# A change to a kernel

A Trainium2 kernel in raw Bass. Each change is traced through the code before it is run; then its result is given, and at the end why.

## The inputs

From the reference program:

~~~python
kernel_name = 'mk_adaln_d1_jaxref_r8_c681f4'
~~~

The reference program's inputs, by name, type and shape:

~~~text
L0_attn_x: float32 [8, 512, 128]
L0_attn_w_qkv: float32 [384, 128]
L0_attn_w_out: float32 [128, 128]
L0_attn_b_out: float32 [128]
L0_ffn_k0: bool [256, 512]
L0_ffn_k1: bool [512, 512]
L0_ffn_k2: bool [512, 128]
L0_ffn_s0: float32 []
L0_ffn_s1: float32 []
L0_ffn_s2: float32 []
L0_c: float32 [8, 128]
L0_wmod: float32 [128, 768]
~~~

## The kernel

This version passes the check below. Parts that the changes do not touch are left out, as marked.

~~~python
from contextlib import ExitStack
import concourse.bass as bass
from concourse import mybir
F32 = mybir.dt.float32
BF16 = mybir.dt.bfloat16
U8 = mybir.dt.uint8
ALU = mybir.AluOpType
ACT = mybir.ActivationFunctionType
AX_X = mybir.AxisListType.X
P = 128
B = 8
S = 512
D = 128
H = 16
HD = D // H
QUAD = 4
NQ = H // QUAD
TB = S // P
HALF = 2 * S
F = 512
KC = F // P
PARTS = 3
# ... lines 23 to 29 stand in the diff
F_RING = 2
LAG = 2
def before(kinds, n, h):
    return sum(PATHS[m][k] in kinds for m in range(H) for k in range(2) if (m, k) <= (n, h))
N_D = before("D", H, 0)
N_A = before("A", H, 0)
N_V = before("V", H, 0)
# ... lines 37 to 52 stand in the diff
            return ctx.enter_context(nc.sbuf_tensor(name, shape, dt))
        def sem(name):
            return ctx.enter_context(nc.semaphore(name))
        Z = ctx.enter_context(nc.psum_tensor("Z", [P, 2, HALF], F32))
        SA = ctx.enter_context(nc.psum_tensor("SA", [P, 2, S], F32))
        OP = ctx.enter_context(nc.psum_tensor("OP", [P, S], F32))
        MB = ctx.enter_context(nc.psum_tensor("MB", [P, S], F32))
        MB4 = MB[:, :].rearrange("p (t d) -> p t d", t=TB)
        QH = sb("QH", [P, H, S], BF16)
        KH = sb("KH", [P, H, S], BF16)
        prob = sb("prob", [P, P_RING, TB * S])
# ... lines 64 to 68 left out
        SQ = sb("SQ", [P, PARTS, S], BF16)
        SK = sb("SK", [P, PARTS, S], BF16)
        rem = sb("rem", [P, 2, S])
        mx = sb("mx", [P, 2, QUAD * TB])
        ms = sb("ms", [QUAD * TB, P])
        mrem = sb("mrem", [QUAD * TB, P])
        mp = sb("mp", [QUAD * TB, PARTS, P], BF16)
        OT = sb("OT", [P, 2, S])
        num = sb("num", [P, S])
        den = sb("den", [P, S])
        xa = sb("xa", [P, TB, D])
# ... lines 80 to 86 stand in the diff
        h2T = sb("h2T", [P, S])
        hid = [sb("hid0", [P, KC, S]), sb("hid1", [P, KC, S])]
        y = sb("y", [P, TB, D])
        wq = sb("wq", [P, D])
        wk = sb("wk", [P, D])
        wv = sb("wv", [P, D])
        wo = sb("wo", [P, D])
        W0 = sb("W0", [P, F])
# ... lines 95 to 104 stand in the diff
        st2 = sb("st2", [P, TB, 6])
        mv2 = sb("mv2", [P, TB, 2])
        rs2 = sb("rs2", [P, TB])
        epst = sb("epst", [P, 1])
        stage = prob[:, 0, :]
        w_rows = stage[:, 0:4 * D].rearrange("p (k d) -> p k d", k=4)
        wm = stage[:, 512:512 + 6 * D]
        cT = stage[:, 1280:1280 + B]
        csil = stage[:, 1296:1296 + B]
        c_rows = stage[0:B, 1408:1408 + D]
# ... lines 115 to 131 stand in the diff
        s_zv = sem("s_zv")
        s_cv = sem("s_cv")
        s_q1 = sem("s_q1")
        s_cp = sem("s_cp")
        s_ln = sem("s_ln")
        s_p = sem("s_p")
# ... lines 138 to 143 stand in the diff
        s_qk = [sem(f"s_qk{g}") for g in range(NQ)]
        s_ot = sem("s_ot")
# ... lines 146 to 154 stand in the diff
        s_xa = sem("s_xa")
        s_xb = sem("s_xb")
        s_st1 = sem("s_st1")
        s_mv1 = sem("s_mv1")
        s_ln1 = sem("s_ln1")
        s_rs1 = sem("s_rs1")
        s_xn = sem("s_xn")
# ... lines 162 to 171 left out
        def need(eng, s, n):
            if not isinstance(n, int) or n > 0:
                eng.wait_ge(s, n)
# ... lines 175 to 177 left out
        def z_taken(eng, b, n, h):
            kind = PATHS[n][h]
            s, per = {"D": (s_cv, N_D), "A": (s_za, N_A), "V": (s_zv, N_V)}[kind]
            need(eng, s, b * per + before(kind, n, h))
        def cubic_ready(eng, b, n, h):
            if PATHS[n][h] == "D":
# ... lines 184 to 192 stand in the diff
                for b in range(B - 2, B + 2):
                    body(b)
            return run
        def col(i, b):
            return mod[:, i, bass.ds(b, 1)]
# ... lines 198 to 226 stand in the diff
            prev = misc_prev(b, i)
            if prev and not second:
                need(pe, s_taken[prev[0]], prev[1] + 1)
            if name == "hT":
# ... lines 231 to 276 stand in the diff
                if n == H:
                    b, n = b + 1, 0
                if not live(b):
# ... lines 280 to 286 left out
                for t in range(2):
                    k0_ = (2 * h + t) * P
                    mm = nc.tensor.matmul(Z[:, h, t * S:(t + 1) * S], KH[:, n, k0_:k0_ + P], QH[:, n, :],
                                          start=True, stop=True)
                mm.then_inc(s_z, 1)
            def logits(n, qts):
                beta, g = (b, n // QUAD + 2) if n < 8 else (b + 1, n // QUAD - 2)
                if not live(beta):
# ... lines 295 to 306 stand in the diff
                beta, g = (b, q) if q >= 0 else (b - 1, q + NQ)
                if not live(beta):
                    return
# ... lines 310 to 313 left out
                for j in range(QUAD):
                    hh = QUAD * g + j
                    mm = nc.tensor.matmul(OP[32 * j:32 * j + 2 * HD, :], Vq[:, tb, hh, :],
                                          prob[:, hh % P_RING, tb * S:(tb + 1) * S],
                                          start=(tb == 0), stop=(tb == TB - 1), skip_group_check=True)
                mm.then_inc(s_pv, 1)
            for n in range(H):
                logits(n, (0, 1))
# ... lines 322 to 335 stand in the diff
            pe_setup(pe)
# ... lines 337 to 348 stand in the diff
                    return
                need(act, s_z, 2 * H * b + 2 * n + h + 1)
                if PATHS[n][h] == "D":
                    i = before("D", n, h)
# ... lines 353 to 359 left out
            def log_of(n):
                beta, m = (b, n - 1) if n else (b - 1, H - 1)
                if live(beta):
                    cubic_ready(act, beta, m, 0)
                    cubic_ready(act, beta, m, 1)
                    nc.scalar.activation(cub[:, m % F_RING], cub[:, m % F_RING], ACT.Ln, scale=-1.0,
                                         bias=2.0).then_inc(s_ln, 1)
            def exp_of(n):
# ... lines 368 to 395 stand in the diff
                        act.wait_ge(s_gat[g], b * NQ * QUAD * 16)
                    nc.scalar.activation(den[:, :], den[:, :], ACT.Ln).then_inc(s_dln, 1)
                if at(8, 0, b - 1):
                    act.wait_ge(s_dln, b)
                    nc.scalar.activation(den[:, :], den[:, :], ACT.Exp, scale=-1.0).then_inc(s_dinv, 1)
                if at(9, 0, b + 2):
                    act.wait_ge(s_mv1, b + 3)
                    need(act, s_xn, b + 2)
                    nc.scalar.activation(rs1[:, :], mv1[:, :, 1], ACT.Ln, bias=epst[:, 0:1]).then_inc(s_ln1, 1)
                if at(9, 1, b + 2):
                    act.wait_ge(s_ln1, b + 3)
# ... lines 407 to 411 left out
                if at(14, 0, b - 1):
                    act.wait_ge(s_ln2, b)
                    nc.scalar.activation(rs2[:, :], rs2[:, :], ACT.Exp, scale=-0.5).then_inc(s_rs2, 1)
# ... lines 415 to 420 left out
                misc(n, 1)
        @block.scalar
        def _(act):
# ... lines 424 to 473 stand in the diff
                    return
                if PATHS[n][h] == "D":
                    i = before("D", n, h)
                    need(dve, s_sq, b * N_D + i)
                    need(dve, s_p, H * b + n + 1 - F_RING)
                    nc.vector.scalar_tensor_tensor(cub[:, n % F_RING, h, :], sq[:, (i - 1) % 2, :], 3.0, Z[:, h, :],
                                                   ALU.add, ALU.mult).then_inc(s_cv, 1)
# ... lines 481 to 485 left out
            def maxima(n, qts):
                beta, g = (b, n // QUAD + 2) if n < 8 else (b + 1, n // QUAD - 2)
                if not live(beta):
                    return
                j = n % QUAD
# ... lines 491 to 505 stand in the diff
                    .then_inc(s_taken[name], 1)
# ... lines 507 to 528 stand in the diff
                    beta, g = (b, q) if q >= 0 else (b - 1, q + NQ)
                    if live(beta):
                        i = NQ * beta + g
                        dve.wait_ge(s_pv, QUAD * (i + 1))
                        need(dve, s_gat[g % 2], (2 * beta + g // 2) * 2 * QUAD * 16)
                        nc.vector.tensor_copy(OT[:, g % 2, :], OP[:, :]).then_inc(s_ot, 1)
                if at(6, 0, b + 2):
                    dve.wait_ge(s_xa, 16 * (b + 3))
                    for t in range(TB):
                        bn = nc.vector.bn_stats(st1[:, t, :], xa[:, t, :])
                    bn.then_inc(s_st1, 1)
                if at(7, 1, b + 2):
                    dve.wait_ge(s_st1, b + 3)
                    need(dve, s_xn, b + 2)
                    apart(dve, b)
# ... lines 544 to 555 stand in the diff
                    need(dve, s_x1n, b - 1)
                    nc.vector.tensor_tensor(x1[:, :, :], MB4, xb[:, :, :], ALU.add).then_inc(s_taken["x1"], 1)
                if at(11, 0, b - 1):
                    dve.wait_ge(s_taken["x1"], b)
                    for t in range(TB):
                        bn = nc.vector.bn_stats(st2[:, t, :], x1[:, t, :])
                    bn.then_inc(s_st2, 1)
                if at(12, 0, b - 1):
                    dve.wait_ge(s_st2, b)
                    need(dve, s_x1n, b - 1)
                    apart(dve, b)
# ... lines 567 to 583 stand in the diff
                    nc.vector.tensor_tensor(y[:, :, :], MB4, x1k[:, :, :], ALU.add).then_inc(s_taken["y"], 1)
            for n in range(H):
                from_z(n, 0)
# ... lines 587 to 594 stand in the diff
            batches(lambda b: dve_batch(dve, b))(nc.vector)
        def pool_setup(pool):
            nc.gpsimd.memset(ident[:, :], 0.0).then_inc(s_id, 1)
            pool.wait_ge(s_id, 1)
            nc.gpsimd.affine_select(out=ident[:, :], in_=ident[:, :], compare_op=ALU.not_equal, fill=1.0, base=0,
# ... lines 600 to 606 stand in the diff
                    return
                i = before("AV", n, h)
                if PATHS[n][h] == "A":
# ... lines 610 to 614 left out
                nc.gpsimd.tensor_tensor(cc, zz, zz, ALU.mult).then_inc(s_q1, 1)
# ... lines 616 to 620 left out
            def normalise(beta, src, mv, rs, dst, s_rs, s_free, s_done, free):
# ... lines 622 to 624 left out
                for t in range(TB):
                    last = nc.gpsimd.tensor_scalar(dst[:, t, :], src[:, t, :], mv[:, t, 0:1], rs[:, t:t + 1],
                                                   ALU.subtract, ALU.mult)
                last.then_inc(s_done, 1)
            def v_in(beta, g):
                if live(beta):
                    i = NQ * beta + g
                    pool.wait_ge(s_taken["v"], beta + 1)
                    need(pool, s_pv, QUAD * (i + 1 - NQ))
                    apart(pool, beta)
                    hs = slice(QUAD * g, QUAD * (g + 1))
                    nc.gpsimd.tensor_copy(Vq[:, :, hs, 0:HD], Vn[:, :, hs, :]).then_inc(s_vq, 1)
# ... lines 637 to 644 stand in the diff
                        nc.gpsimd.tensor_scalar(dst[:, 1, :], rem[:, i, :], 1.0, 0.0, ALU.mult, ALU.add)\
                            .then_inc(s_part2, 1)
# ... lines 647 to 657 stand in the diff
                        pool.wait_ge(s_mp, k + 1)
                        nc.gpsimd.tensor_tensor(mrem[:, :], ms[:, :], mp[:, 0, :], ALU.subtract)\
                            .then_inc(s_mp, 1)
                        pool.wait_ge(s_mp, k + 2)
                        apart(pool, b)
                        nc.gpsimd.tensor_scalar(mp[:, 1, :], mrem[:, :], 1.0, 0.0, ALU.mult, ALU.add).then_inc(s_mp, 1)
                        pool.wait_ge(s_mp, k + 3)
                        nc.gpsimd.tensor_tensor(mp[:, 2, :], mrem[:, :], mp[:, 1, :], ALU.subtract)\
                            .then_inc(s_mp, 1)
                if at(8, 1, b - 1):
# ... lines 668 to 673 stand in the diff
                    pool.wait_ge(s_taken["x1"], b - 1)
                    need(pool, s_taken["y"], b - 2)
                    apart(pool, b)
                    nc.gpsimd.tensor_scalar(x1k[:, :, :], x1[:, :, :], 1.0, 0.0, ALU.mult, ALU.add).then_inc(s_x1k, 1)
# ... lines 678 to 691 left out
        @block.gpsimd
        def _(pool):
# ... lines 694 to 727 stand in the diff
                beta, gg = (b, g + 1) if g < NQ - 1 else (b + 1, 0)
                if live(beta):
                    sp_need(sp, b, s_mp, 4 * (NQ * beta + gg + 1))
# ... lines 731 to 736 stand in the diff
                beta, gg = (b, g - 2) if g >= 2 else (b - 1, g + 2)
# ... lines 738 to 744 stand in the diff
                        sp.dma_start(den[r:r + HD, :], OT[32 * j + HD:32 * j + 2 * HD, gg % 2, :]).then_inc(s_gat[gg % 2], 16)
                if g == 3 and live(b - 2):
                    sp_need(sp, b, s_taken["y"], b - 1)
                    sp.dma_start(out_t[:, bass.ds((b - 2) * TB, TB), :], y[:, :, :]).then_inc(s_out, 16)
        @block.sync
        def _(sp):
            sp_setup(sp)
            batches(lambda b: sp_batch(sp, b))(nc.sync)
            sp.wait_ge(s_out, 16 * B)
# ... lines 754 to 766 left out
        args.append(nc.dram_tensor(name, a.shape, mybir.dt.from_np(a.dtype), kind="ExternalInput").ap())
# ... lines 768 to 771 left out
~~~

## The check

Each version is built for the chip and then run in the instruction-level simulator with its race detector on. The run must end, and the outputs must be finite and agree with the reference within bounds. A version can fail by a data race, a semaphore race, a deadlock, NaN or inf, wrong values, a read of memory that it has not written, or a refusal by the build. The simulator fills memory that was never written with NaN and refuses most reads of bytes that still belong to an earlier tile. The race detector takes semaphore waits and drains, with what follows from them, as order. Queue order serves between TensorE's matmuls and transposes, except in the row-tile case below; on another engine it does not order a compute instruction's write after an earlier compute instruction's read, whatever the distance. It also counts as data races, when nothing orders them, two engines on one PSUM bank and 32-partition quadrant, reads included; two matmuls from different row tiles of one tiling mode into one bank and quadrant; and two Pool instructions in which different Q7 cores both read or both write the same 16 partitions, the cores being counted from each operand's start partition. A wait on an engine's compute instruction covers its earlier compute instructions. Most reads of SBUF or PSUM bytes last written under another tensor's name are refused, padding included.

## Change 1, to the kernel above

~~~diff
--- before.py
+++ after.py
@@ -23,7 +23,7 @@
 NROW = PARTS * PARTS * HD
 MROW = 96
 EPS = 1e-5
-LOADS = 11
+E_DMAS = PARTS + 1
 SCALE = HD ** -0.5
 PATHS = [("D", "D") for n in range(H)]
 P_RING = 8
@@ -37,16 +37,19 @@
 N_P = N_A + N_V
 assert N_D % 2 == 0 and N_P % 2 == 0
 MISC = [
-    (0, 0, "hT", 1), (0, 1, "mT0", 0), (1, 0, "q", 1), (2, 0, "k", 1), (3, 0, "h2T", -2), (3, 1, "l0_0", -2),
-    (4, 0, "l0_1", -2), (4, 1, "mT1", 0), (5, 0, "l0_2", -2), (5, 1, "l0_3", -2), (6, 0, "l1_0", -2),
-    (7, 0, "l1_1", -2), (8, 1, "mT2", 0), (9, 0, "l1_2", -2), (10, 0, "proj", -1), (10, 1, "x1", -1),
-    (11, 0, "l1_3", -2), (12, 0, "v", 1), (12, 1, "mT3", 1), (13, 0, "l2", -2), (14, 0, "y", -2),
+    (0, "hT", 1), (1, "q", 1), (2, "k", 1), (3, "h2T", -2), (4, "l0_0", -2), (5, "l0_1", -2), (6, "l0_2", -2),
+    (7, "l0_3", -2), (8, "l1_0", -2), (9, "l1_1", -2), (10, "x1", -1), (11, "l1_2", -2), (12, "l1_3", -2),
+    (13, "v", 1), (14, "y", -2),
 ]
-LONG = ("l1_0", "l1_1", "l1_2", "l1_3", "l2")
+LONG = ("l1_0", "l1_1", "l1_2", "l1_3", "y")
+STEP = {name: step for step, name, _ in MISC}
 def live(beta):
     return not isinstance(beta, int) or 0 <= beta < B
 def adaln_block(nc, x, w_qkv, w_out, b_out, k0, k1, k2, s0, s1, s2, c, wmod, out):
     x_t = x.rearrange("b (t p) d -> p (b t) d", p=P)
+    parts_q = nc.dram_tensor("parts_q", (NQ, PARTS, QUAD * HD, S), BF16, kind="Internal").ap()
+    parts_k = nc.dram_tensor("parts_k", (NQ, PARTS, QUAD * HD, S), BF16, kind="Internal").ap()
+    gate_rows = nc.dram_tensor("gate_rows", (B, 3 * D), F32, kind="Internal").ap()
     out_t = out.rearrange("b (t p) d -> p (b t) d", p=P)
     with ExitStack() as ctx:
         def sb(name, shape, dt=F32):
@@ -80,7 +83,11 @@
         xn = sb("xn", [P, TB, D])
         hT = sb("hT", [P, S])
         xb = sb("xb", [P, TB, D])
-        z12 = sb("z12", [P, S])
+        woG = sb("woG", [P, D])
+        W2G = sb("W2G", [P, KC, D])
+        gA = sb("gA", [P, 2 * D])
+        gB = sb("gB", [P, D])
+        one = sb("one", [1, P])
         x1 = sb("x1", [P, TB, D])
         x1k = sb("x1k", [P, TB, D])
         x1n = sb("x1n", [P, TB, D])
@@ -95,10 +102,8 @@
         W1 = sb("W1", [P, KC, F])
         W2 = sb("W2", [P, KC, D])
         ident = sb("ident", [P, P])
-        mod = sb("mod", [P, 8, B])
-        gtmp = sb("gtmp", [P, 3, B])
+        mod = sb("mod", [P, 4, B])
         sv = sb("sv", [P, 3])
-        bo = sb("bo", [P, 1])
         st1 = sb("st1", [P, TB, 6])
         mv1 = sb("mv1", [P, TB, 2])
         rs1 = sb("rs1", [P, TB])
@@ -115,17 +120,41 @@
         c_exp = stage[0:B, 1536:1536 + D]
         c_inv = stage[0:B, 1664:1664 + D]
         c_sil = stage[0:B, 1792:1792 + D]
+        side = prob[0:B, 2, :]
+        g_in = side[:, 0:2 * D]
+        g_sign = side[:, 256:256 + 2 * D]
+        g_abs = side[:, 512:512 + 2 * D]
+        g_row = side[:, 768:768 + 3 * D]
+        bo8 = side[:, 1280:1280 + D]
         k_u8 = prob[:, 1, :].bitcast(U8)
         k0u = k_u8[:, 0:2 * F].rearrange("p (a n) -> p a n", a=2)
         k1u = k_u8[:, 1024:1024 + KC * F].rearrange("p (a n) -> p a n", a=KC)
         k2u = k_u8[:, 4096:4096 + KC * D].rearrange("p (a n) -> p a n", a=KC)
-        s_ld = sem("s_ld")
+        ld_c = sem("ld_c")
+        ld_w = sem("ld_w")
+        ld_s = sem("ld_s")
+        ld_k = sem("ld_k")
         s_id = sem("s_id")
         s_apart = sem("s_apart")
-        s_su_pe = sem("s_su_pe")
-        s_su_v = sem("s_su_v")
-        s_su_a = sem("s_su_a")
-        s_su_g = sem("s_su_g")
+        s_eps = sem("s_eps")
+        s_cexp = sem("s_cexp")
+        s_silu = sem("s_silu")
+        s_csT = sem("s_csT")
+        s_csil = sem("s_csil")
+        s_wT = sem("s_wT")
+        s_wcp = sem("s_wcp")
+        s_modp = sem("s_modp")
+        s_mod = sem("s_mod")
+        s_gate = sem("s_gate")
+        s_gw = sem("s_gw")
+        s_sv = sem("s_sv")
+        s_wts = sem("s_wts")
+        s_W0 = sem("s_W0")
+        s_gA = sem("s_gA")
+        s_gB = sem("s_gB")
+        s_wog = sem("s_wog")
+        s_w2g = sem("s_w2g")
+        s_parts = sem("s_parts")
         s_z = sem("s_z")
         s_sq = sem("s_sq")
         s_za = sem("s_za")
@@ -138,6 +167,7 @@
         s_pv = sem("s_pv")
         s_a = sem("s_a")
         s_mx = sem("s_mx")
+        s_mt = sem("s_mt")
         s_ms = sem("s_ms")
         s_mp = sem("s_mp")
         s_mrow = [sem(f"s_mrow{g}") for g in range(NQ)]
@@ -146,9 +176,8 @@
         s_gat = [sem(f"s_gat{g}") for g in range(2)]
         s_vq = sem("s_vq")
         s_one = sem("s_one")
-        s_ones_k = sem("s_ones_k")
-        s_made = {m[2]: sem("made_" + m[2]) for m in MISC}
-        s_taken = {m[2]: sem("taken_" + m[2]) for m in MISC}
+        s_made = {m[1]: sem("made_" + m[1]) for m in MISC}
+        s_taken = {m[1]: sem("taken_" + m[1]) for m in MISC}
         s_part1 = sem("s_part1")
         s_part2 = sem("s_part2")
         s_part3 = sem("s_part3")
@@ -184,9 +213,11 @@
                 need(eng, s_cv, b * N_D + before("D", n, h))
             else:
                 need(eng, s_cp, b * N_P + before("AV", n, h))
+        def quad_before(b, n):
+            return (b, n // QUAD + 1) if n // QUAD < NQ - 1 else (b + 1, 0)
         def batches(body):
             def run(eng):
-                for b in range(-2, 3):
+                for b in range(-1, 3):
                     body(b)
                 with eng.Fori(3, B - 2) as b:
                     body(b)
@@ -198,29 +229,32 @@
         block = ctx.enter_context(nc.Block())
         def pe_setup(pe):
             pe.wait_ge(s_id, 2)
-            pe.wait_ge(s_ld, LOADS * 16)
+            pe.wait_ge(s_silu, 3)
+            nc.tensor.transpose(MB[:, 0:B], c_sil, ident[0:B, 0:B]).then_inc(s_csT, 1)
+            pe.wait_ge(ld_w, 3 * 16)
             for i in range(4):
-                mm = nc.tensor.transpose(MB4[:, i, :], w_rows[:, i, :], ident[:, :])
-            mm.then_inc(s_su_pe, 1)
-            pe.wait_ge(s_su_v, 9)
-            nc.tensor.transpose(MB[:, 0:B], c_sil, ident[0:B, 0:B]).then_inc(s_su_pe, 1)
-            pe.wait_ge(s_su_v, 10)
-            for i in range(6):
-                mm = nc.tensor.matmul(MB[:, 64 + i * B:64 + (i + 1) * B], wm[:, i * D:(i + 1) * D], csil,
+                mm = nc.tensor.transpose(SA[:, 0, i * D:(i + 1) * D], w_rows[:, i, :], ident[:, :])
+            mm.then_inc(s_wT, 1)
+            pe.wait_ge(s_csil, 1)
+            for n, i in enumerate((0, 1, 3, 4)):
+                nc.tensor.matmul(MB[:, 64 + n * B:64 + (n + 1) * B], wm[:, i * D:(i + 1) * D], csil,
+                                 start=True, stop=True)
+            for n, i in enumerate((2, 5)):
+                mm = nc.tensor.matmul(SA[0:B, 1, n * D:(n + 1) * D], csil, wm[:, i * D:(i + 1) * D],
                                       start=True, stop=True)
-            mm.then_inc(s_su_pe, 1)
-            pe.wait_ge(s_su_v, 19)
-            pe.wait_ge(s_one, 3)
-            pe.wait_ge(s_ones_k, 1)
+            mm.then_inc(s_modp, 1)
+            pe.wait_ge(s_mod, 1)
+            pe.wait_ge(s_wcp, 1)
+            pe.wait_ge(s_gate, 1)
         def misc_prev(b, i):
             while True:
                 i, b = (i - 1, b) if i else (len(MISC) - 1, b - 1)
-                if live(b + MISC[i][3]):
-                    return MISC[i][2], b + MISC[i][3]
+                if live(b + MISC[i][2]):
+                    return MISC[i][1], b + MISC[i][2]
                 if isinstance(b, int) and b < -2:
                     return None
         def misc_product(pe, b, i, second=False):
-            _, _, name, off = MISC[i]
+            _, name, off = MISC[i]
             beta = b + off
             if not live(beta):
                 return
@@ -231,46 +265,50 @@
                 pe.wait_ge(s_xn, beta + 1)
                 for t in range(TB):
                     mm = nc.tensor.transpose(MB4[:, t, :], xn[:, t, :], ident[:, :])
-            elif name[:2] == "mT":
-                g = int(name[2])
-                need(pe, s_mx, 64 * beta + 16 * ((g + 1) % NQ if name != "mT3" else 0) + 16)
-                gg = (g + 1) % NQ
-                mm = nc.tensor.transpose(MB[0:QUAD * TB, 0:P], mx[:, gg % 2, :], ident[:, :])
             elif name in "qk":
                 pe.wait_ge(s_taken["hT"], beta + 1)
                 mm = nc.tensor.matmul(MB[:, :], (wq if name == "q" else wk)[:, :], hT[:, :], start=True, stop=True)
             elif name == "v":
                 for t in range(TB):
                     mm = nc.tensor.matmul(MB4[:, t, :], hT[:, t * P:(t + 1) * P], wv[:, :], start=True, stop=True)
-            elif name == "proj":
+            elif name == "x1":
                 pe.wait_ge(s_att, beta + 1)
-                mm = nc.tensor.matmul(MB[:, :], wo[:, :], num[:, :], start=True, stop=True)
-            elif name == "x1":
-                pe.wait_ge(s_taken["proj"], beta + 1)
+                pe.wait_ge(s_wog, beta + 1)
                 for t in range(TB):
-                    mm = nc.tensor.transpose(MB4[:, t, :], z12[:, t * P:(t + 1) * P], ident[:, :])
+                    nc.tensor.matmul(MB4[:, t, :], num[:, t * P:(t + 1) * P], woG[:, :], start=True, stop=False)
+                    mm = nc.tensor.matmul(MB4[:, t, :], one[:, :], gA[0:1, D:2 * D], start=False, stop=True)
             elif name == "h2T":
                 pe.wait_ge(s_x1n, beta + 1)
                 for t in range(TB):
                     mm = nc.tensor.transpose(MB4[:, t, :], x1n[:, t, :], ident[:, :])
             elif name[:2] == "l0":
                 pe.wait_ge(s_taken["h2T"], beta + 1)
+                if isinstance(beta, int) and beta == 0:
+                    pe.wait_ge(s_wts, 2)
+                    pe.wait_ge(s_W0, 2)
                 m = int(name[3])
                 mm = nc.tensor.matmul(MB[:, :], W0[:, m * P:(m + 1) * P], h2T[:, :], start=True, stop=True)
-            elif name in LONG:
-                layer = int(name[1])
+            elif name[:2] == "l1":
                 if not second:
                     for m in range(KC):
-                        pe.wait_ge(s_taken[f"l{layer - 1}_{m}"], beta + 1)
+                        pe.wait_ge(s_taken[f"l0_{m}"], beta + 1)
+                m = int(name[3])
                 for kc in range(KC // 2, KC) if second else range(KC // 2):
-                    w = W2[:, kc, :] if layer == 2 else W1[:, kc, int(name[3]) * P:(int(name[3]) + 1) * P]
-                    mm = nc.tensor.matmul(MB[:, :], w, hid[layer - 1][:, kc, :], start=(kc == 0), stop=(kc == KC - 1))
+                    mm = nc.tensor.matmul(MB[:, :], W1[:, kc, m * P:(m + 1) * P], hid[0][:, kc, :],
+                                          start=(kc == 0), stop=(kc == KC - 1))
                 if not second:
                     return
             elif name == "y":
-                pe.wait_ge(s_taken["l2"], beta + 1)
-                for t in range(TB):
-                    mm = nc.tensor.transpose(MB4[:, t, :], z12[:, t * P:(t + 1) * P], ident[:, :])
+                if not second:
+                    pe.wait_ge(s_w2g, beta + 1)
+                    for m in range(KC):
+                        pe.wait_ge(s_taken[f"l1_{m}"], beta + 1)
+                for t in range(TB // 2, TB) if second else range(TB // 2):
+                    for kc in range(KC):
+                        mm = nc.tensor.matmul(MB4[:, t, :], hid[1][:, kc, t * P:(t + 1) * P], W2G[:, kc, :],
+                                              start=(kc == 0), stop=(kc == KC - 1))
+                if not second:
+                    return
             mm.then_inc(s_made[name], 1)
         def pe_batch(pe, b):
             def scores(b, n, h):
@@ -295,12 +333,21 @@
                     return
                 hh = QUAD * g + n % QUAD
                 if n % QUAD == 0 and qts[0] == 0:
-                    need(pe, s_qk[g], (beta + 1) * 2 * PARTS * PARTS * 16)
+                    need(pe, s_qk[g], (beta + 1) * E_DMAS * 16)
                 for qt in qts:
                     i = 64 * beta + TB * hh + qt
                     need(pe, s_mx, i - 1)
+                    if n % QUAD == 0 and qt == TB - 1:
+                        need(pe, s_ms, NQ * beta + g)
                     nc.tensor.matmul(SA[:, qt % 2, :], QH[0:MROW, hh, qt * P:(qt + 1) * P], KH[0:MROW, hh, :],
                                      start=True, stop=True).then_inc(s_a, 1)
+            def maxima_across(n):
+                beta, g = quad_before(b, n)
+                if n % QUAD or not live(beta):
+                    return
+                follows = n != 8 or live(b + 1)
+                pe.wait_ge(s_mx, TB * H * beta + TB * QUAD * (g + 1) + (2 if follows else 0))
+                nc.tensor.transpose(SA[0:QUAD * TB, 1, 0:P], mx[:, g % 2, :], ident[:, :]).then_inc(s_mt, 1)
             def with_v(n):
                 q = (n - LAG) // QUAD - 1
                 tb = (n - LAG) % QUAD
@@ -322,14 +369,16 @@
                 with_v(n)
                 misc_at(pe, b, n, 0)
                 scores(b, n + 1, 0)
-                logits(n, (2, 3))
+                logits(n, (2,))
+                maxima_across(n)
+                logits(n, (3,))
                 misc_at(pe, b, n, 1)
                 scores(b, n + 1, 1)
         def misc_at(pe, b, n, place):
             for i, m in enumerate(MISC):
-                if m[:2] == (n, place):
+                if m[0] == n and not place:
                     misc_product(pe, b, i)
-                elif place and m[0] == n and m[2] in LONG:
+                elif m[0] == n and m[1] in LONG:
                     misc_product(pe, b, i, second=True)
         @block.tensor
         def _(pe):
@@ -337,12 +386,14 @@
             batches(lambda b: pe_batch(pe, b))(nc.tensor)
         def act_setup(act):
             nc.scalar.preload_act_table_set("natural_log_exp_and_others")
-            act.wait_ge(s_ld, LOADS * 16)
-            nc.scalar.activation(c_exp, c_rows, ACT.Exp, scale=-1.0).then_inc(s_su_a, 1)
-            act.wait_ge(s_su_v, 1)
-            act.wait_ge(s_one, 2)
-            ones = KH[MROW:MROW + PARTS, :, :]
-            nc.scalar.activation(ones, ones, ACT.Identity, bias=1.0).then_inc(s_ones_k, 1)
+            act.wait_ge(ld_c, 16)
+            nc.scalar.activation(c_exp, c_rows, ACT.Exp, scale=-1.0).then_inc(s_cexp, 1)
+            act.wait_ge(s_eps, 1)
+            act.wait_ge(s_mv1, 1)
+            nc.scalar.activation(rs1[:, :], mv1[:, :, 1], ACT.Ln, bias=epst[:, 0:1]).then_inc(s_ln1, 1)
+            act.wait_ge(s_ln1, 1)
+            nc.scalar.activation(rs1[:, :], rs1[:, :], ACT.Exp, scale=-0.5).then_inc(s_rs1, 1)
+            act.wait_ge(s_mod, 3)
         def act_batch(act, b):
             def from_z(n, h):
                 if not live(b) or PATHS[n][h] == "V":
@@ -368,28 +419,31 @@
                 beta, m = (b, n - 1) if n else (b - 1, H - 1)
                 if live(beta):
                     need(act, s_ln, H * beta + m + 1)
+                    if isinstance(beta, int) and beta == 0 and m == 0:
+                        act.wait_ge(s_wts, 2)
+                        act.wait_ge(s_W0, 2)
+                        act.wait_ge(s_gw, 16)
                     need(act, s_pv, QUAD * (NQ * beta + m // QUAD - 1))
                     nc.scalar.activation(prob[:, m % P_RING, :], cub[:, m % F_RING].rearrange("p a n -> p (a n)"),
                                          ACT.Exp, scale=-1.0).then_inc(s_p, 1)
             def misc(n, place):
                 def at(step, where, beta):
                     return (n, place) == (step, where) and live(beta)
-                if at(0, 0, b + 1):
+                if at(STEP["hT"], 1, b + 1):
                     act.wait_ge(s_made["hT"], b + 2)
                     need(act, s_made["v"], b + 1)
                     nc.scalar.activation(hT[:, :], MB[:, :], ACT.Identity, scale=col(1, b + 1), bias=col(0, b + 1))\
                         .then_inc(s_taken["hT"], 1)
-                for i, (step, name, dst) in enumerate(((1, "q", SQ), (2, "k", SK))):
-                    if at(step, 0, b + 1):
+                for name, dst in (("q", SQ), ("k", SK)):
+                    if at(STEP[name], 1, b + 1):
                         act.wait_ge(s_made[name], b + 2)
-                        for g in range(NQ):
-                            need(act, s_qk[g], (b + 1) * 2 * PARTS * PARTS * 16)
+                        need(act, s_parts, (b + 1) * 2 * PARTS * 16)
                         nc.scalar.activation(dst[:, 0, :], MB[:, :], ACT.Copy, scale=SCALE if name == "q" else 1.0)\
                             .then_inc(s_part1, 1)
-                if at(3, 0, b - 2):
+                if at(STEP["h2T"], 1, b - 2):
                     act.wait_ge(s_made["h2T"], b - 1)
                     need(act, s_made["l0_3"], b - 2)
-                    nc.scalar.activation(h2T[:, :], MB[:, :], ACT.Identity, scale=col(4, b - 2), bias=col(3, b - 2))\
+                    nc.scalar.activation(h2T[:, :], MB[:, :], ACT.Identity, scale=col(3, b - 2), bias=col(2, b - 2))\
                         .then_inc(s_taken["h2T"], 1)
                 if at(7, 1, b - 1):
                     for g in range(2):
@@ -424,50 +478,65 @@
             act_setup(act)
             batches(lambda b: act_batch(act, b))(nc.scalar)
         def dve_setup(dve):
-            nc.vector.memset(epst[:, :], EPS).then_inc(s_su_v, 1)
-            nc.vector.memset(OP[:, :], 0.0)
-            dve.wait_ge(s_ld, LOADS * 16)
-            nc.vector.tensor_tensor(W0[:, :], k0u[:, 0, :], k0u[:, 1, :], ALU.subtract).then_inc(s_su_v, 1)
-            nc.vector.tensor_scalar(W1[:, :, :], k1u, 2.0, -1.0, ALU.mult, ALU.add)
-            nc.vector.tensor_scalar(W2[:, :, :], k2u, 2.0, -1.0, ALU.mult, ALU.add)
-            dve.wait_ge(s_su_v, 2)
-            nc.vector.tensor_scalar(W0[:, :], W0[:, :], 2.0, None, ALU.mult).then_inc(s_su_v, 1)
-            dve.wait_ge(s_su_a, 1)
-            nc.vector.tensor_scalar(c_exp, c_exp, 1.0, None, ALU.add).then_inc(s_su_v, 1)
-            dve.wait_ge(s_su_v, 4)
-            nc.vector.reciprocal(c_inv, c_exp).then_inc(s_su_v, 1)
-            dve.wait_ge(s_su_v, 5)
-            nc.vector.tensor_tensor(c_sil, c_rows, c_inv, ALU.mult).then_inc(s_su_v, 1)
-            dve.wait_ge(s_su_pe, 1)
+            nc.vector.memset(epst[:, :], EPS).then_inc(s_eps, 1)
+            dve.wait_ge(s_xa, 16)
+            for t in range(TB):
+                bn = nc.vector.bn_stats(st1[:, t, :], xa[:, t, :])
+            bn.then_inc(s_st1, 1)
+            dve.wait_ge(s_st1, 1)
+            for t in range(TB):
+                bn = nc.vector.bn_aggr(mv1[:, t, :], st1[:, t, :])
+            bn.then_inc(s_mv1, 1)
+            dve.wait_ge(s_cexp, 1)
+            nc.vector.tensor_scalar(c_exp, c_exp, 1.0, None, ALU.add).then_inc(s_silu, 1)
+            dve.wait_ge(s_silu, 1)
+            nc.vector.reciprocal(c_inv, c_exp).then_inc(s_silu, 1)
+            dve.wait_ge(s_silu, 2)
+            nc.vector.tensor_tensor(c_sil, c_rows, c_inv, ALU.mult).then_inc(s_silu, 1)
+            dve.wait_ge(s_rs1, 1)
+            for t in range(TB):
+                last = nc.vector.tensor_scalar(xn[:, t, :], xa[:, t, :], mv1[:, t, 0:1], rs1[:, t:t + 1],
+                                               ALU.subtract, ALU.mult)
+            last.then_inc(s_xn, 1)
+            dve.wait_ge(s_csT, 1)
+            nc.vector.tensor_copy(csil, MB[:, 0:B]).then_inc(s_csil, 1)
+            dve.wait_ge(s_wT, 1)
             for i, w in enumerate((wq, wk)):
                 nc.vector.tensor_copy(w[:, :].rearrange("p (g d j) -> p g d j", g=NQ, d=HD),
-                                      MB4[:, i, :].rearrange("p (g j d) -> p g d j", g=NQ, d=HD))\
-                    .then_inc(s_su_v, 1)
-            nc.vector.tensor_copy(wv[:, :], MB4[:, 2, :])
-            nc.vector.tensor_copy(wo[:, :], MB4[:, 3, :]).then_inc(s_su_v, 1)
-            dve.wait_ge(s_su_pe, 2)
-            nc.vector.tensor_copy(csil, MB[:, 0:B]).then_inc(s_su_v, 1)
-            dve.wait_ge(s_su_pe, 3)
-            M6 = MB[:, 64:64 + 6 * B].rearrange("p (i b) -> p i b", i=6)
-            nc.vector.tensor_copy(mod[:, 0:6, :], M6).then_inc(s_su_v, 1)
-            dve.wait_ge(s_su_v, 11)
-            for i in (1, 4):
-                nc.vector.tensor_scalar(mod[:, i, :], mod[:, i, :], 1.0, None, ALU.add)
-            for n, i in enumerate((2, 5)):
-                nc.vector.tensor_scalar(gtmp[:, 0, :], mod[:, i, :], 0.0, 2.0, ALU.is_ge, ALU.mult)
-                nc.vector.tensor_scalar(gtmp[:, 1, :], mod[:, i, :], -1.0, None, ALU.mult).then_inc(s_su_v, 1)
-                dve.wait_ge(s_su_v, 12 + 3 * n)
-                nc.vector.tensor_tensor(gtmp[:, 2, :], gtmp[:, 1, :], mod[:, i, :], ALU.max).then_inc(s_su_v, 1)
-                dve.wait_ge(s_su_v, 13 + 3 * n)
-                nc.vector.tensor_scalar(gtmp[:, 2, :], gtmp[:, 2, :], 0.25, None, ALU.max)
-                nc.vector.tensor_scalar(gtmp[:, 0, :], gtmp[:, 0, :], -1.0, None, ALU.add).then_inc(s_su_v, 1)
-                dve.wait_ge(s_su_v, 14 + 3 * n)
-                nc.vector.tensor_tensor(mod[:, i, :], gtmp[:, 0, :], gtmp[:, 2, :], ALU.mult).then_inc(s_su_g, 1)
-                dve.wait_ge(s_su_g, n + 1)
-            nc.vector.tensor_scalar(mod[:, 5, :], mod[:, 5, :], sv[:, 2:3], None, ALU.mult)
-            nc.vector.tensor_scalar(mod[:, 6, :], mod[:, 2, :], bo[:, 0:1], None, ALU.mult).then_inc(s_su_v, 1)
-            nc.vector.tensor_scalar(sv[:, 0:2], sv[:, 0:2], 2.0, None, ALU.mult).then_inc(s_su_v, 1)
-            dve.wait_ge(s_su_v, 19)
+                                      SA[:, 0, i * D:(i + 1) * D].rearrange("p (g j d) -> p g d j", g=NQ, d=HD))
+            nc.vector.tensor_copy(wv[:, :], SA[:, 0, 2 * D:3 * D])
+            nc.vector.tensor_copy(wo[:, :], SA[:, 0, 3 * D:4 * D]).then_inc(s_wcp, 1)
+            dve.wait_ge(s_modp, 1)
+            M4 = MB[:, 64:64 + 4 * B].rearrange("p (i b) -> p i b", i=4)
+            nc.vector.tensor_copy(mod[:, :, :], M4).then_inc(s_mod, 1)
+            dve.wait_ge(s_mod, 1)
+            for i in (1, 3):
+                nc.vector.tensor_scalar(mod[:, i, :], mod[:, i, :], 1.0, None, ALU.add).then_inc(s_mod, 1)
+            nc.vector.tensor_copy(g_in, SA[0:B, 1, 0:2 * D]).then_inc(s_gate, 1)
+        def dve_gates(dve):
+            dve.wait_ge(s_gate, 1)
+            nc.vector.tensor_scalar(g_sign, g_in, 0.0, 2.0, ALU.is_ge, ALU.mult)
+            nc.vector.tensor_scalar(g_abs, g_in, -1.0, None, ALU.mult).then_inc(s_gate, 1)
+            dve.wait_ge(s_gate, 2)
+            nc.vector.tensor_tensor(g_abs, g_abs, g_in, ALU.max).then_inc(s_gate, 1)
+            dve.wait_ge(s_gate, 3)
+            nc.vector.tensor_scalar(g_abs, g_abs, 0.25, None, ALU.max)
+            nc.vector.tensor_scalar(g_sign, g_sign, -1.0, None, ALU.add).then_inc(s_gate, 1)
+            dve.wait_ge(s_gate, 4)
+            nc.vector.tensor_tensor(g_sign, g_sign, g_abs, ALU.mult).then_inc(s_gate, 1)
+            dve.wait_ge(s_gate, 5)
+            dve.wait_ge(ld_s, 4 * 16)
+            nc.vector.tensor_scalar(g_row[:, 0:D], g_sign[:, 0:D], 1.0, None, ALU.mult)
+            nc.vector.tensor_tensor(g_row[:, D:2 * D], g_sign[:, 0:D], bo8, ALU.mult)
+            nc.vector.tensor_scalar(g_row[:, 2 * D:3 * D], g_sign[:, D:2 * D], sv[0:B, 2:3], None, ALU.mult)\
+                .then_inc(s_gate, 1)
+            nc.vector.tensor_scalar(sv[:, 0:2], sv[:, 0:2], 2.0, None, ALU.mult).then_inc(s_sv, 1)
+            nc.vector.memset(OP[:, :], 0.0)
+            dve.wait_ge(s_sv, 1)
+            dve.wait_ge(ld_k, 3 * 16)
+            nc.vector.tensor_tensor(W0[:, :], k0u[:, 0, :], k0u[:, 1, :], ALU.subtract).then_inc(s_W0, 1)
+            dve.wait_ge(s_W0, 1)
+            nc.vector.tensor_scalar(W0[:, :], W0[:, :], 2.0, None, ALU.mult).then_inc(s_W0, 1)
         def dve_batch(dve, b):
             def from_z(n, h):
                 if not live(b) or PATHS[n][h] == "A":
@@ -491,15 +560,22 @@
                 for qt in qts:
                     need(dve, s_a, 64 * beta + TB * (QUAD * g + j) + qt + 1)
                     if j == 0 and qt == 0:
-                        gg = (g + 2) % NQ
-                        name = f"mT{(gg - 1) % NQ}"
-                        need(dve, s_made[name], beta if g < 2 else beta + 1)
+                        need(dve, s_mt, NQ * beta + g - 1)
                     nc.vector.tensor_reduce(mx[:, g % 2, j * TB + qt:j * TB + qt + 1], SA[:, qt % 2, :], AX_X, ALU.max)\
                         .then_inc(s_mx, 1)
+            def take_maxima(n):
+                beta, g = quad_before(b, n)
+                if n % QUAD or not live(beta):
+                    return
+                i = NQ * beta + g
+                dve.wait_ge(s_mt, i + 1)
+                need(dve, s_mp, 4 * i)
+                nc.vector.tensor_scalar(ms[:, :], SA[0:QUAD * TB, 1, 0:P], -1.0, -1.0, ALU.mult, ALU.add)\
+                    .then_inc(s_ms, 1)
             def relu_of(name, beta):
                 layer, m = int(name[1]), int(name[3])
                 dve.wait_ge(s_made[name], beta + 1)
-                last = "l1_3" if layer == 0 else "l2"
+                last = "l1_3" if layer == 0 else "y"
                 if m == 0:
                     need(dve, s_made[last], beta)
                 nc.vector.tensor_scalar(hid[layer][:, m, :], MB[:, :], sv[:, layer:layer + 1], 0.0, ALU.mult, ALU.max)\
@@ -507,22 +583,14 @@
             def misc(n, place):
                 def at(step, where, beta):
                     return (n, place) == (step, where) and live(beta)
-                for g, (step, beta) in enumerate(((0, b), (4, b), (8, b), (12, b + 1))):
-                    if at(step, 1, beta):
-                        gg = (g + 1) % NQ
-                        dve.wait_ge(s_made[f"mT{g}"], beta + 1)
-                        need(dve, s_mp, 4 * (NQ * beta + gg))
-                        nc.vector.tensor_scalar(ms[:, :], MB[0:QUAD * TB, 0:P], -1.0, -1.0, ALU.mult, ALU.add)\
-                            .then_inc(s_taken[f"mT{g}"], 1)
-                for i, (step, name, src, scale) in enumerate(((1, "q", SQ, SCALE), (2, "k", SK, 1.0))):
+                for i, (step, name, src, scale) in enumerate(((STEP["q"], "q", SQ, SCALE), (STEP["k"], "k", SK, 1.0))):
                     if at(step, 1, b + 1):
                         dve.wait_ge(s_part1, 2 * (b + 1) + i + 1)
                         need(dve, s_part3, 2 * b + i + 1)
                         nc.vector.scalar_tensor_tensor(rem[:, i, :], MB[:, :], scale, src[:, 0, :],
                                                        ALU.mult, ALU.subtract).then_inc(s_taken[name], 1)
-                for step, where, name in ((3, 1, "l0_0"), (4, 0, "l0_1"), (5, 0, "l0_2"), (5, 1, "l0_3"),
-                                          (6, 1, "l1_0"), (7, 1, "l1_1"), (9, 1, "l1_2"), (11, 1, "l1_3")):
-                    if at(step, where, b - 2):
+                for step, name, _ in MISC:
+                    if name[:2] in ("l0", "l1") and at(step, 1, b - 2):
                         relu_of(name, b - 2)
                 if n % QUAD == (LAG + QUAD - 1) % QUAD and place == 1:
                     q = (n - LAG) // QUAD - 1
@@ -544,12 +612,7 @@
                     for t in range(TB):
                         bn = nc.vector.bn_aggr(mv1[:, t, :], st1[:, t, :])
                     bn.then_inc(s_mv1, 1)
-                if at(10, 0, b - 1):
-                    dve.wait_ge(s_made["proj"], b)
-                    need(dve, s_made["y"], b - 2)
-                    nc.vector.tensor_scalar(z12[:, :], MB[:, :], col(2, b - 1), col(6, b - 1), ALU.mult, ALU.add)\
-                        .then_inc(s_taken["proj"], 1)
-                if at(10, 1, b - 1):
+                if at(STEP["x1"], 1, b - 1):
                     dve.wait_ge(s_made["x1"], b)
                     dve.wait_ge(s_xb, 16 * b)
                     need(dve, s_x1k, b - 1)
@@ -567,17 +630,12 @@
                     for t in range(TB):
                         bn = nc.vector.bn_aggr(mv2[:, t, :], st2[:, t, :])
                     bn.then_inc(s_mv2, 1)
-                if at(13, 1, b - 2):
-                    dve.wait_ge(s_made["l2"], b - 1)
-                    need(dve, s_made["x1"], min(b, B) if isinstance(b, int) else b)
-                    nc.vector.tensor_scalar(z12[:, :], MB[:, :], col(5, b - 2), None, ALU.mult)\
-                        .then_inc(s_taken["l2"], 1)
-                if at(12, 0, b + 1):
+                if at(STEP["v"], 1, b + 1):
                     dve.wait_ge(s_made["v"], b + 2)
                     need(dve, s_vq, NQ * (b + 1))
                     nc.vector.tensor_copy(Vn[:, :, :, :].rearrange("p t h d -> p t (h d)"), MB4)\
                         .then_inc(s_taken["v"], 1)
-                if at(14, 0, b - 2):
+                if at(STEP["y"], 1, b - 2):
                     dve.wait_ge(s_made["y"], b - 1)
                     need(dve, s_x1k, b - 1)
                     need(dve, s_out, 16 * (b - 2))
@@ -587,8 +645,11 @@
                 maxima(n, (0, 1))
                 misc(n, 0)
                 from_z(n, 1)
+                take_maxima(n)
                 maxima(n, (2, 3))
                 misc(n, 1)
+                if n == 5 and isinstance(b, int) and b == -1:
+                    dve_gates(dve)
         @block.vector
         def _(dve):
             dve_setup(dve)
@@ -600,7 +661,14 @@
                                     pattern=[[-1, P]], channel_multiplier=1).then_inc(s_id, 1)
             for t in (QH, KH):
                 nc.gpsimd.memset(t[:, :, :].bitcast(F32), 0.0).then_inc(s_one, 1)
+            pool.wait_ge(s_one, 2)
+            nc.gpsimd.memset(KH[MROW:MROW + PARTS, :, :], 1.0).then_inc(s_one, 1)
+            pool.wait_ge(s_one, 3)
             nc.gpsimd.memset(Vq[:, :, :, HD:2 * HD], 1.0).then_inc(s_one, 1)
+            nc.gpsimd.memset(one[:, :], 1.0).then_inc(s_one, 1)
+            pool.wait_ge(ld_k, 3 * 16)
+            nc.gpsimd.tensor_scalar(W1[:, :, :], k1u, 2.0, -1.0, ALU.mult, ALU.add).then_inc(s_wts, 1)
+            nc.gpsimd.tensor_scalar(W2[:, :, :], k2u, 2.0, -1.0, ALU.mult, ALU.add).then_inc(s_wts, 1)
         def pool_batch(pool, b):
             def from_z(n, h):
                 if not live(b) or PATHS[n][h] == "D":
@@ -637,8 +705,8 @@
             def misc(n, place):
                 def at(step, where, beta):
                     return (n, place) == (step, where) and live(beta)
-                for i, (step, dst) in enumerate(((2, SQ), (3, SK))):
-                    if at(step, 0, b + 1):
+                for i, (name, dst) in enumerate((("q", SQ), ("k", SK))):
+                    if at(STEP[name] + 1, 0, b + 1):
                         k = 2 * (b + 1) + i + 1
                         pool.wait_ge(s_taken["qk"[i]], b + 2)
                         apart(pool, b)
@@ -647,11 +715,11 @@
                         pool.wait_ge(s_part2, k)
                         nc.gpsimd.tensor_tensor(dst[:, 2, :], rem[:, i, :], dst[:, 1, :], ALU.subtract)\
                             .then_inc(s_part3, 1)
-                for g, (step, beta) in enumerate(((1, b), (5, b), (9, b), (13, b + 1))):
-                    if at(step, 0, beta):
-                        gg = (g + 1) % NQ
+                if n % QUAD == 1 and place == 0:
+                    beta, gg = quad_before(b, n - 1)
+                    if live(beta):
                         k = 4 * (NQ * beta + gg)
-                        pool.wait_ge(s_taken[f"mT{g}"], beta + 1)
+                        pool.wait_ge(s_ms, NQ * beta + gg + 1)
                         need(pool, s_mrow[(gg - 1) % NQ], (beta + (gg > 0)) * PARTS * 16)
                         apart(pool, b)
                         nc.gpsimd.tensor_scalar(mp[:, 0, :], ms[:, :], 1.0, 0.0, ALU.mult, ALU.add).then_inc(s_mp, 1)
@@ -668,6 +736,16 @@
                     pool.wait_ge(s_dinv, b)
                     nc.gpsimd.tensor_tensor(num[:, :], num[:, :], den[:, :], ALU.mult)\
                         .then_inc(s_att, 1)
+                if at(5, 1, b - 2):
+                    pool.wait_ge(s_gB, 16 * (b - 1))
+                    need(pool, s_made["y"], b - 2)
+                    for kc in range(KC):
+                        tt = nc.gpsimd.tensor_tensor(W2G[:, kc, :], W2[:, kc, :], gB[:, :], ALU.mult)
+                    tt.then_inc(s_w2g, 1)
+                if at(6, 1, b - 1):
+                    pool.wait_ge(s_gA, 16 * b)
+                    need(pool, s_made["x1"], b - 1)
+                    nc.gpsimd.tensor_tensor(woG[:, :], wo[:, :], gA[:, 0:D], ALU.mult).then_inc(s_wog, 1)
                 if at(10, 1, b + 2):
                     normalise(b + 2, xa, mv1, rs1, xn, s_rs1, s_made["hT"], s_xn, b + 2)
                 if at(0, 0, b - 2) :
@@ -694,34 +772,46 @@
             pool_setup(pool)
             batches(lambda b: pool_batch(pool, b))(nc.gpsimd)
         def sp_setup(sp):
-            sp.dma_start(w_rows[:, 0:3, :], w_qkv.rearrange("(k p) d -> p k d", p=P)).then_inc(s_ld, 16)
-            sp.dma_start(w_rows[:, 3, :], w_out).then_inc(s_ld, 16)
-            sp.dma_start(c_rows, c).then_inc(s_ld, 16)
-            sp.dma_start(wm, wmod).then_inc(s_ld, 16)
-            sp.dma_start(k0u, k0.rearrange("(a p) n -> p a n", p=P)).then_inc(s_ld, 16)
-            sp.dma_start(k1u, k1.rearrange("(a p) n -> p a n", p=P)).then_inc(s_ld, 16)
-            sp.dma_start(k2u, k2.rearrange("(a p) n -> p a n", p=P)).then_inc(s_ld, 16)
-            sp.dma_start(bo[:, :], b_out.rearrange("(d a) -> d a", a=1)).then_inc(s_ld, 16)
+            sp.dma_start(xa[:, :, :], x_t[:, 0:TB, :]).then_inc(s_xa, 16)
+            sp.dma_start(c_rows, c).then_inc(ld_c, 16)
+            sp.dma_start(w_rows[:, 0:3, :], w_qkv.rearrange("(k p) d -> p k d", p=P)).then_inc(ld_w, 16)
+            sp.dma_start(wm, wmod).then_inc(ld_w, 16)
+            sp.dma_start(w_rows[:, 3, :], w_out).then_inc(ld_w, 16)
             for i, s in enumerate((s0, s1, s2)):
-                sp.dma_start(sv[:, i:i + 1], s.partition_broadcast(P)).then_inc(s_ld, 16)
+                sp.dma_start(sv[:, i:i + 1], s.partition_broadcast(P)).then_inc(ld_s, 16)
+            sp.dma_start(bo8, b_out.partition_broadcast(B)).then_inc(ld_s, 16)
+            sp.dma_start(k0u, k0.rearrange("(a p) n -> p a n", p=P)).then_inc(ld_k, 16)
+            sp.dma_start(k1u, k1.rearrange("(a p) n -> p a n", p=P)).then_inc(ld_k, 16)
+            sp.dma_start(k2u, k2.rearrange("(a p) n -> p a n", p=P)).then_inc(ld_k, 16)
         def sp_need(sp, b, s, n):
             need(sp, s, n)
             apart(sp, b)
         def sp_batch(sp, b):
             for g in range(NQ):
+                if g == 1 and live(b + 1):
+                    sp_need(sp, b, s_qk[NQ - 1], (b + 1) * E_DMAS * 16)
+                    for i, (src, dst) in enumerate(((SQ, parts_q), (SK, parts_k))):
+                        for a in range(PARTS):
+                            if a < 2:
+                                sp_need(sp, b, s_part3 if a else s_part1, 2 * (b + 1) + i + 1)
+                            sp.dma_start(dst[:, a], src[:, a, :]).then_inc(s_parts, 16)
                 beta, gg = (b, NQ - 1) if g == 0 else (b + 1, g - 1)
                 if live(beta):
-                    sp_need(sp, b, s_part3, 2 * beta + 2)
+                    if g == 1:
+                        sp_need(sp, b, s_parts, (beta + 1) * 2 * PARTS * 16)
                     sp_need(sp, b, s_z, 2 * QUAD * (NQ * (beta - 1) + gg + 1))
                     if isinstance(beta, int) and beta == 0 and gg == 0:
-                        sp.wait_ge(s_one, 2)
-                    rows = slice(32 * gg, 32 * gg + 32)
+                        sp.wait_ge(s_one, 3)
                     heads = slice(QUAD * gg, QUAD * gg + QUAD)
                     for a in range(PARTS):
-                        for c_ in range(PARTS):
-                            r = (PARTS * a + c_) * HD
-                            sp.dma_start(QH[r:r + HD, heads, :], SQ[rows, a, :]).then_inc(s_qk[gg], 16)
-                            sp.dma_start(KH[r:r + HD, heads, :], SK[rows, c_, :]).then_inc(s_qk[gg], 16)
+                        r = a * PARTS * HD
+                        rows = parts_q[gg, a].rearrange("(d j) s -> d (j s)", d=HD)
+                        sp.dma_start(QH[r:r + PARTS * HD, heads, :], rows.partition_broadcast(PARTS)).then_inc(s_qk[gg], 16)
+                    rows = parts_k[gg].rearrange("c (d j) s -> (c d) (j s)", d=HD)
+                    sp.dma_start(KH[0:NROW, heads, :], rows.partition_broadcast(PARTS)).then_inc(s_qk[gg], 16)
+                if g == 2 and isinstance(b, int) and b == -1:
+                    sp.wait_ge(s_gate, 6)
+                    sp.dma_start(gate_rows, g_row).then_inc(s_gw, 16)
                 if g == 0 and live(b + 2):
                     sp_need(sp, b, s_xn, b + 2)
                     sp.dma_start(xa[:, :, :], x_t[:, bass.ds((b + 2) * TB, TB), :]).then_inc(s_xa, 16)
@@ -731,6 +821,14 @@
                     for a in range(PARTS):
                         sp.dma_start(QH[MROW + a:MROW + a + 1, QUAD * gg:QUAD * gg + QUAD, :], mp[:, a, :])\
                             .then_inc(s_mrow[gg], 16)
+                if g == 1 and live(b - 1):
+                    if isinstance(b, int) and b == 1:
+                        sp.wait_ge(s_gw, 16)
+                    sp_need(sp, b, s_made["x1"], b - 1)
+                    sp.dma_start(gA[:, :], gate_rows[bass.ds(b - 1, 1), 0:2 * D].partition_broadcast(P)).then_inc(s_gA, 16)
+                if g == 1 and live(b - 2):
+                    sp_need(sp, b, s_w2g, b - 2)
+                    sp.dma_start(gB[:, :], gate_rows[bass.ds(b - 2, 1), 2 * D:3 * D].partition_broadcast(P)).then_inc(s_gB, 16)
                 if g == 2 and live(b - 1):
                     sp_need(sp, b, s_taken["x1"], b - 1)
                     sp.dma_start(xb[:, :, :], x_t[:, bass.ds((b - 1) * TB, TB), :]).then_inc(s_xb, 16)
@@ -738,7 +836,7 @@
                 if live(beta):
                     sp_need(sp, b, s_ot, NQ * beta + gg + 1)
                     if gg == 0:
-                        sp_need(sp, b, s_made["proj"], beta)
+                        sp_need(sp, b, s_made["x1"], beta)
                     for j in range(QUAD):
                         r = 32 * gg + HD * j
                         sp.dma_start(num[r:r + HD, :], OT[32 * j:32 * j + HD, gg % 2, :]).then_inc(s_gat[gg % 2], 16)
~~~

### Trace

1. Diff in order.
 - Constants: `LOADS` becomes `E_DMAS = 4`; `MISC` shrinks to 15 steps, with `proj`, `l2` and `mT*` gone.
 - New DRAM tensors `parts_q`, `parts_k`, `gate_rows`. New SBUF `woG, W2G, gA, gB, one`; `z12, gtmp, bo` go and `mod` shrinks.
 - `side` views `prob` slot 2. The load and setup semaphores are split; `batches` starts at -1.
 - PE: new setup, x1 and y products with gated weights, `maxima_across` into `SA` bank 1.
 - ACT, DVE: batch -2's LayerNorm moves to setup; `dve_gates`, `take_maxima`. Pool: weights, `W2G`, `woG`.
 - SP: parts through DRAM, broadcast loads of QH/KH, gate rows.

2. Setup PSUM. PE transposes `c_sil` into MB, then four blocks into SA bank 0. It writes MB again only after `s_csil` 1, which DVE gives after reading MB. The gate matmuls write SA bank 1 while DVE may read bank 0, which is another bank. PE leaves setup after `s_mod` 1, `s_wcp` 1 and `s_gate` 1, so every DVE read of MB and SA has ended. No conflict.

3. Modulation indices. `(0, 1, 3, 4)` go to `mod` 0..3, with 1.0 added at 1 and 3. hT uses col 1 and 0, h2T col 3 and 2. ACT waits `s_mod` 3. The indices agree.

4. Dropping batch -2. Setup gives one increment each to `s_xa` (16), `s_st1, s_mv1, s_ln1, s_rs1, s_xn`. At b=-1 hT needs `s_xn` 1; stats for beta 1 need `s_xa` 32, loaded after `s_xn` 1; `s_ln1` rises to 2 and its wait is b+3=2. DVE overwrites `st1` after its earlier wait on `s_rs1`, which follows `s_mv1`. ACT overwrites `rs1` after `s_xn` 1. `misc_prev` at b=-1, i=0 finds nothing live and returns None. The body of `apart` is left out, so its counts stay unchecked.

5. Early use of prob slots. Stage, k bytes and `side` lie in slots 0, 1, 2. Before the first Exp of beta 0, ACT waits `s_wts` 2, `s_W0` 2, `s_gw` 16, and in setup `s_mod` 3. DVE's `side` reads precede `s_W0`; the DMA read ends with `s_gw`; PE's stage reads precede `s_modp`. All readers are covered. The `OP` memset precedes `s_W0` too, and PV consumes probabilities made after that; its own waits are left out.

6. Gates. `s_gate` runs 1 (copy), 2, 3, 4, 5, 6; each dependent read has a wait. `bo8` and `sv` are guarded by `ld_s` 64, which counts four DMAs. SP waits 6 at b=-1, g=2; DVE reaches `dve_gates` after n=5 of that batch. Its need there is only `ld_k` 48 beyond local counts, so no cycle.

7. Ones. Does PE read KH rows 96..98 before the memset? The memset is ordered by `s_one` 2 against the whole-KH memset although its start partition maps other Q7 cores. SP waits `s_one` 3 before the first QH/KH DMA, and PE waits `s_qk`. `one` is covered by `s_wog`, a later Pool instruction. Vq ones precede `s_vq`; PE's wait for it lies in omitted lines.

8. DRAM parts layout. SQ partitions are g, d, j. `parts_q[gg, a]` as `d (j s)` is [8, 2048]; broadcast by 3 gives 24 rows in order c, d, placed at 24a. Formerly r=(3a+c)*8+d: equal. `parts_k[gg]` as (c d) has 24 rows, c stride 16384 = 8*2048, so it merges; broadcast over a gives 72 = `NROW`. `E_DMAS`*16 = 64 matches 3+1 DMAs.

9. Parts reuse. At g=1 of batch b SP waits only `s_qk[3]` (b+1)*64, then overwrites parts for beta b+1. The Trainium skill (DMA page) says completion is not FIFO per issuing engine, so are groups 0, 1, 2 of beta b read? `s_z` 32b, waited for group 3, follows PE's logits at n=8 and n=12 of batch b-1, which waited `s_qk[0]` and `s_qk[1]`. For group 2: at g=0 SP waits `s_mp` 4*(4b+2). That Pool chain follows `s_ms`, then `s_mt` from `maxima_across(0)`, issued on PE after `logits(0, (0, 1))`, which waited `s_qk[2]`. All four are ordered. At b=0 the numbers are 0 for `s_z`, with groups 0 and 1 also covered by the PE queue before that transpose.

10. SQ/SK reuse: ACT waits `s_parts` (b+1)*96 before part 0; Pool's parts follow it. SP waits part1 for a=0 and part3 for a=1, which covers a=2. QH/KH loads wait `s_parts` (beta+1)*96, with exactly 96 issued per beta.

11. `maxima_across` in SA bank 1. At n=0 of b it waits `s_mx` 64b+34: quad 1 complete plus qt 0 and 1 of the next head, so DVE has left bank 1. At n=8, b=7 nothing follows and it waits 512. Then logits qt=3 needs `s_ms` 4*beta+g; `take_maxima` gives i+1, the same number. The `mx` slot reuse waits `s_mt` 4*beta+g-1, quad g-2's transpose. On DVE `take_maxima` stands before `maxima(n, (2, 3))`, and PE has transposed before qt=3: no cycle. Pool waits `s_ms`; DVE's rewrite of `ms` waits `s_mp` 4i.

12. x1 and y. x1: num as stationary gives [s, d], and the gate on d lies along woG's columns; bias row is one.T @ gA[D:2D]. Each t group opens and closes before the next `start=True`, so the bank-wide clearing of written bits described by the Trainium skill (PSUM page) harms nothing. The K=1 matmul starts at row 0, and no other row tile of its mode writes MB. y similarly completes kc 0..3 per t, across the two halves.

13. Gate buffers. gA rewrite waits `s_made["x1"]` b-1, whose PE product also waited `s_wog`; gB waits `s_w2g`. W2G waits `s_made["y"]` b-2, woG `s_made["x1"]` b-1. SP issues both after the `s_mp` wait served by Pool at n=5 place 0; Pool waits for gB at n=5 place 1. Order fits. `gate_rows` reads wait `s_gw` at b=1. num's rewrite waits `s_made["x1"]` beta, made at step 10 independently of later SP work. `W0/W1` first use waits `s_wts`, `s_W0` at beta 0.

14. Builder matters. Broadcast slices have shapes unlike their destinations, [P,1,256] against [P,256]; the mrow DMA already moves [16,128] into [1,4,512], so equal counts likely serve here too. Space: added 4608 bytes per partition, removed about 2276; the net is small, and hidden tensors prevent a full total.

15. Weighing. No fault is found in the printed lines. The riskiest new access is the rewrite of `parts_q`/`parts_k` with only `s_qk[3]` waited; `sp_need(sp, b, s_mp, 4 * (NQ * beta + gg + 1))` at g=0 closes it for group 2. Residual risk lies in `apart` and space. The forecast is a pass.

Verdict before the run: it passes the check (chance of passing: 80 in 100).

### Result

The version passed the check.

## Why change 1 passed

A near version read memory that it had not written, or went out of bounds:

~~~text
RuntimeError: Attempt to read data for sbuf tensor SQ (id: 14) accessed memory that's uninitialized
~~~

From that version to this one:

~~~diff
--- before.py
+++ after.py
@@ -793,5 +793,5 @@
                     for i, (src, dst) in enumerate(((SQ, parts_q), (SK, parts_k))):
                         for a in range(PARTS):
-                            if a != 1:
+                            if a < 2:
                                 sp_need(sp, b, s_part3 if a else s_part1, 2 * (b + 1) + i + 1)
                             sp.dma_start(dst[:, a], src[:, a, :]).then_inc(s_parts, 16)
~~~

Each part of `SQ` and `SK` has its own writing instruction. ACT writes part 0 and increments `s_part1`. Pool writes part 1, increments `s_part2`, waits `s_part2` at k, then writes part 2 and increments `s_part3`. SP now copies these parts to `parts_q` and `parts_k` one at a time, where the old code waited `s_part3` at `2 * beta + 2` before any load.

With `if a < 2:` and `s_part3 if a else s_part1`, the a=0 copy waits `s_part1`. The a=1 copy waits `s_part3` at 2(b+1)+i+1, which at b=-1 is 1 for `SQ` and 2 for `SK`. That count implies part 1 as well as part 2, and SP issues a=2 after that wait.

The near version's `if a != 1:` leaves a=1 with no wait of its own. Its copy starts after `s_part1` alone, while DVE and Pool have yet to produce the remainder and part 1. The message, a read of uninitialized `SQ`, fits the first trip with i=0 and a=1; it names the tensor but not the part, and the waits printed for a=0 and a=2 leave only that pair. On later batches the same gap would permit stale parts (not run).

The deciding rule comes from the code and the message: a DMA reads its source with only the order that SP's waits establish. Reuse is held by `need(act, s_parts, (b + 1) * 2 * PARTS * 16)`, which ACT passes before rewriting part 0.

On a chip. No chip run of this version is shown, and a pass in the simulator leaves that open.

The trace in hindsight. The forecast was right. Step 10 decided it: "waits part3 for a=1, which covers a=2" is the order the near version lost. Step 15 ranked the DRAM rewrite as riskiest, and step 9 closes that too.

Step 6 is false at "Its need there is only `ld_k` 48 beyond local counts": `dve_gates` also waits `ld_s` at 4*16 = 64. Both are setup loads, so no cycle follows.

Doubts about `apart` (step 4), PV's waits (step 5), the `Vq` wait (step 7), and the space total and broadcast shapes (step 14) rested on left-out lines or a guess; the pass settles them for the build and simulator only.

To carry over. When one wait before a block of DMAs is split into waits per part, list each part's writer and check that a wait before that part's copy implies its increment, including copies that rely on an earlier iteration's wait.
